# A change to a kernel

A Trainium2 kernel in raw Bass. Each change is traced through the code before it is run; then its result is given, and at the end why.

## The inputs

From the reference program:

~~~python
kernel_name = 'mk_dlrm_tower_d1_rec_r8_d5a166'
~~~

The reference program's inputs, by name, type and shape:

~~~text
dense_ctx: float32 [512, 16]
ids: int32 [512, 40]
tbl_0: float32 [125000, 64]
tbl_1: float32 [1000, 64]
tbl_2: float32 [1000, 64]
tbl_3: float32 [1250, 64]
tbl_4: float32 [1000, 64]
tbl_5: float32 [125000, 64]
tbl_6: float32 [12500, 64]
tbl_7: float32 [12500, 64]
tbl_8: float32 [12500, 64]
tbl_9: float32 [125000, 64]
tbl_10: float32 [12500, 64]
tbl_11: float32 [1000, 64]
tbl_12: float32 [1000, 64]
tbl_13: float32 [12500, 64]
tbl_14: float32 [1250, 64]
tbl_15: float32 [1250, 64]
tbl_16: float32 [1000, 64]
tbl_17: float32 [1000, 64]
tbl_18: float32 [1000, 64]
tbl_19: float32 [1250, 64]
tbl_20: float32 [12500, 64]
tbl_21: float32 [1000, 64]
tbl_22: float32 [1250, 64]
tbl_23: float32 [1250, 64]
tbl_24: float32 [1250, 64]
tbl_25: float32 [1250, 64]
tbl_26: float32 [1250, 64]
tbl_27: float32 [12500, 64]
tbl_28: float32 [1000, 64]
tbl_29: float32 [1250, 64]
tbl_30: float32 [1000, 64]
tbl_31: float32 [1000, 64]
tbl_32: float32 [1000, 64]
tbl_33: float32 [1250, 64]
tbl_34: float32 [1250, 64]
tbl_35: float32 [1250, 64]
tbl_36: float32 [1250, 64]
tbl_37: float32 [1250, 64]
tbl_38: float32 [1250, 64]
tbl_39: float32 [1000, 64]
W_top1: float32 [796, 512]
b_top1: float32 [512]
W_top2: float32 [512, 256]
b_top2: float32 [256]
W_top3: float32 [256, 1]
L0_rec_W: float32 [780, 64, 64]
~~~

## The kernel

This version passes the check below. Lines that stand in the diff are not repeated here, as marked.

~~~python
from contextlib import ExitStack
import numpy as np
import concourse.bass as bass
from concourse import mybir
F32 = mybir.dt.float32
F32R = mybir.dt.float32r
I32 = mybir.dt.int32
ALU = mybir.AluOpType
ACT = mybir.ActivationFunctionType
P = 128
B, F, D = 512, 40, 64
BT = B // P
NPAIR = F // 2
ND = 16
N1, N2 = 512, 256
SEL_ROWS = 32
BANK_TILES = 64
CHUNK_STEPS = 8
SLOTS = 2 * CHUNK_STEPS
RAW, HL, STAT = 3, 2, 3
XB = 3
TR = 125
# ... lines 23 to 49 stand in the diff
    return bank, q, i // across
def z_groups():
    groups, n = [], 0
    while n < NT:
        w = 4 if n // BANK_TILES < NBANK - 1 else 3
        groups.append(list(range(n, n + w)))
        n += w
    return groups
GROUPS = z_groups()
def build(nc, dense_t, ids, ids_t, tables, w_pairs, w1_main, w1_last, w1_dense, b1, w2, b2, w3, out):
    with ExitStack() as ctx:
        def sb(name, shape, dt=F32):
            return ctx.enter_context(nc.sbuf_tensor(name, shape, dt))
        def ps(name, shape):
            return ctx.enter_context(nc.psum_tensor(name, shape, F32))
        def sem(name):
            return ctx.enter_context(nc.semaphore(name))
        idx = sb("idx", [P, BT, F], I32)
        rows = sb("rows", [P, F * BT * D])
        rows_v = rows[:, :].rearrange("p (k q c d) -> p k q c d", k=NPAIR, q=BT, c=2)
        V = sb("V", [P, NPAIR, B])
        VX = sb("VX", [P, 2, B])
        xs = sb("xs", [P, 2, 2, B], F32R)
        X = sb("X", [P, XB, 2, 2, B], F32R)
        wraw = sb("wraw", [P, RAW, SLOTS * D])
        wh = sb("wh", [P, HL, SLOTS * D], F32R)
# ... lines 76 to 93 stand in the diff
        RMAX = max(max(v) for v in PER.values())
        assert all(tables[2 * k + c].shape[0] == TR * PER[k][c] for k in PICKED for c in range(2))
        tab = rows[:, 0:2 * 2 * RMAX * D].rearrange("p (i c n) -> p i c n", i=2, c=2)
        idb = rows[:, 2 * 2 * RMAX * D:2 * 2 * RMAX * D + 4 * B].bitcast(I32).rearrange("p (i c b) -> p i c b", i=2, c=2)
        picked_under = -(-(4 * RMAX * D + 4 * B) // (2 * BT * D))
        one = zT[:, 0:2 * UNITS, :].rearrange("p (u c) b -> p u c b", c=2)
        row0 = sb("row0", [P, 2 * len(PICKED)])
        U = [ps(f"U{i}", [P, 2, B]) for i in range(UB)]
        zp = ps("zp", [P, B])
        T = ps("T", [P, B])
        ids_in = sem("ids_in")
        small_in = sem("small_in")
        w_mlp_in = sem("w_mlp_in")
        ident0, ident_ready = sem("ident0"), sem("ident_ready")
        sel0, sel_ready = sem("sel0"), sem("sel_ready")
        w1_zeroed = sem("w1_zeroed")
        rows_in = [sem(f"rows_in{k}") for k in range(NPAIR)]
        transposed = sem("transposed")
        v_saved, t_saved = sem("v_saved"), sem("t_saved")
        vx_in = sem("vx_in")
        x_low = sem("x_low")
        x_in = [sem(f"x_in{i}") for i in range(XB)]
        row0_ready = sem("row0_ready")
        table_in = [sem(f"table_in{i}") for i in range(2)]
        one_made, one_used = sem("one_made"), sem("one_used")
        raw_in = [sem(f"raw_in{i}") for i in range(RAW)]
        w_high, w_low = sem("w_high"), sem("w_low")
# ... lines 121 to 155 stand in the diff
        @block.gpsimd
        def _(pool):
            pool.memset(ident[:, :], 0.0).then_inc(ident0, 1)
            pool.wait_ge(ident0, 1)
            pool.affine_select(out=ident[:, :], in_=ident[:, :], compare_op=ALU.not_equal, fill=1.0, base=0,
                               pattern=[[-1, P]], channel_multiplier=1).then_inc(ident_ready, 1)
            for i, (k, c) in enumerate((k, c) for k in PICKED for c in range(2)):
                pool.iota(row0[0:TR, i:i + 1], [[0, 1]], base=0, channel_multiplier=PER[k][c],
                          allow_small_or_imprecise_dtypes=True).then_inc(row0_ready, 1)
            pool.wait_ge(ids_in, 16)
            for k in reversed(range(NPAIR)):
                if k in PICKED:
                    continue
                if k == picked_under - 1:
                    pool.wait_ge(one_used, n_units)
                for f in (2 * k, 2 * k + 1):
                    for q in range(BT):
# ... lines 173 to 180 stand in the diff
                i = PICKED.index(k)
                if i >= 2:
                    sp.wait_ge(one_used, units_before[PICKED[i - 1]])
                for c in range(2):
                    sp.dma_start(tab[0:TR, i % 2, c, 0:PER[k][c] * D],
                                 tables[2 * k + c].rearrange("(p r) d -> p (r d)", p=TR)).then_inc(table_in[i % 2], 16)
                sp.dma_start(idb[0:TR, i % 2], ids_t[2 * k:2 * k + 2, :].partition_broadcast(TR)
                             ).then_inc(table_in[i % 2], 16)
            load_tables(PICKED[0])
            sp.dma_start(idx[:, :, :], ids.rearrange("(q p) f -> p q f", p=P)).then_inc(ids_in, 16)
            def load_raw(j):
                if j >= RAW:
                    sp.wait_ge(w_low, j - RAW + 1)
                    sp.wait_ge(w_placed, 4 * (j - RAW + 1))
                sp.dma_start(wraw[:, j % RAW, :], w_pairs[j]).then_inc(raw_in[j % RAW], 16)
            def spread_pair(k):
                a = arrival(k)
                sp.wait_ge(t_saved, a + 1)
                sp.wait_ge(x_low, a + 1)
                if a >= XB:
                    sp.wait_ge(u_done, last_step_of[k + XB] + 1)
                for c in range(2):
                    for half in range(2):
                        sp.dma_start(X[half * D:(half + 1) * D, a % XB, c].bitcast(F32),
                                     xs[c * D:(c + 1) * D, a % 2].bitcast(F32)).then_inc(x_in[a % XB], 16)
# ... lines 206 to 212 stand in the diff
            for j in range(RAW):
                load_raw(j)
            load_tables(PICKED[1])
# ... lines 216 to 222 stand in the diff
                    if x == PICKED[1]:
                        load_tables(PICKED[2])
                    spread_pair(x)
                if what == "B" and x % 2:
                    place_pairs(x // 2)
# ... lines 228 to 238 stand in the diff
            sp.wait_ge(y_out, 16)
        @block.scalar
        def _(act):
            def split_high(j):
                act.wait_ge(raw_in[j % RAW], 16 * (j // RAW + 1))
# ... lines 244 to 260 stand in the diff
                nc.scalar.copy(V[:, k, :], T[:, :]).then_inc(v_saved, 1)
                if a >= 2:
                    act.wait_ge(x_in[(a - 2) % XB], 64 * ((a - 2) // XB + 1))
                nc.scalar.copy(xs[:, a % 2, 0, :], T[:, :]).then_inc(t_saved, 1)
# ... lines 265 to 287 stand in the diff
                save_z(saved)
                saved += 1
            act.wait_ge(small_in, 64)
            for n in range(N1 // P):
                act.wait_ge(h_done, n + 1)
                nc.scalar.activation(h1[:, n, :], U[n // 2][:, n % 2, :], ACT.Relu,
                                     bias=b1_sb[:, n:n + 1]).then_inc(h_saved, 1)
            for n in range(N2 // P):
                act.wait_ge(h_done, N1 // P + n + 1)
                nc.scalar.activation(h2[:, n, :], U[2][:, n, :], ACT.Relu,
                                     bias=b2_sb[:, n:n + 1]).then_inc(h_saved, 1)
            act.wait_ge(y_done, 1)
            nc.scalar.copy(y_sb[0:1, :], T[0:1, :]).then_inc(y_saved, 1)
        @block.vector
        def _(dve):
            def split_low(j):
                dve.wait_ge(w_high, j + 1)
                if j >= HL:
                    dve.wait_ge(w_placed, 4 * (j - HL + 1))
                nc.vector.tensor_tensor(wl[:, j % HL, :], wraw[:, j % RAW, :], wh[:, j % HL, :].bitcast(F32),
                                        ALU.subtract).then_inc(w_low, 1)
            def split_pair(k):
                a = arrival(k)
# ... lines 311 to 331 stand in the diff
                    last = nc.vector.tensor_tensor(p[:, 1, :], u[:, 1, :], VX[:, 0, :], ALU.mult)
                else:
                    m = names[0][1]
                    last = nc.vector.tensor_tensor(p[:, :, :], u[:, :, :],
                                                   V[:, m:m + 1, :].broadcast_to([P, 2, B]), ALU.mult)
                last.then_inc(mult_done, 1)
            nc.vector.memset(sel[:, :], 0.0).then_inc(sel0, 1)
            dve.wait_ge(sel0, 1)
            for q in range(2):
                nc.vector.memset(sel[q * D:(q + 1) * D, SEL_ROWS - 2 + q:SEL_ROWS - 1 + q], 1.0).then_inc(sel_ready, 1)
            def select(k):
                i = PICKED.index(k)
                dve.wait_ge(table_in[i % 2], 48 * (i // 2 + 1))
                if i == 0:
                    dve.wait_ge(row0_ready, 2 * len(PICKED))
                for t in range(max(PER[k])):
                    unit = units_before[k] + t
                    if unit >= UNITS:
                        dve.wait_ge(one_used, unit - UNITS + 1)
                    for c in range(2):
                        if t < PER[k][c]:
                            nc.vector.tensor_scalar(one[0:TR, unit % UNITS, c, :], idb[0:TR, i % 2, c, :],
                                                    row0[0:TR, 2 * i + c:2 * i + c + 1], float(t),
                                                    ALU.subtract, ALU.is_equal).then_inc(one_made, 1)
            waiting = []
            for what, x in order:
                if what == "T":
                    if x in PICKED:
                        select(x)
                    if x == PICKED[0]:
                        for j in range(2):
# ... lines 363 to 374 stand in the diff
        @block.tensor
        def _(pe):
            def transposes(k):
# ... lines 378 to 383 stand in the diff
                        pe.wait_ge(one_made, made_before[k] + sum(min(t + 1, r) for r in PER[k]))
                        for c in range(2):
                            if t < PER[k][c]:
                                last = nc.tensor.matmul(T[c * D:(c + 1) * D, :],
                                                        tab[0:TR, PICKED.index(k) % 2, c, t * D:(t + 1) * D],
                                                        one[0:TR, unit % UNITS, c, :],
                                                        start=t == 0, stop=t == PER[k][c] - 1)
                        last.then_inc(one_used, 1)
                        if t == max(PER[k]) - 1:
                            pe.wait_ge(one_used, unit + 1)
                            nc.tensor.nop().then_inc(transposed, 1)
                    return
                if a == 1:
                    pe.wait_ge(ident_ready, 1)
                pe.wait_ge(rows_in[k], 2 * BT * 16)
                for q in range(BT):
                    last = nc.tensor.transpose(T[:, q * P:(q + 1) * P],
# ... lines 401 to 425 stand in the diff
                    pe.wait_ge(z_saved, bank)
                for n in tiles:
                    _, q, r = z_place(n)
                    s, c = TILES[n]
                    of_quadrant = [m for m in range(bank * BANK_TILES, min(NT, (bank + 1) * BANK_TILES))
# ... lines 431 to 437 stand in the diff
            for what, x in order:
                if what == "T":
# ... lines 440 to 463 stand in the diff
                        pe.wait_ge(h_saved, b + 1)
                    last = nc.tensor.matmul(U[2][:, n, :], w2_sb[:, b, n * P:(n + 1) * P], h1[:, b, :],
                                            start=b == 0, stop=b == N1 // P - 1)
                last.then_inc(h_done, 1)
            pe.wait_ge(t_saved, NPAIR)
            for b in range(N2 // P):
                pe.wait_ge(h_saved, N1 // P + b + 1)
                last = nc.tensor.matmul(T[0:1, :], w3_sb[:, b:b + 1], h2[:, b, :], start=b == 0,
                                        stop=b == N2 // P - 1)
            last.then_inc(y_done, 1)
def laid_out(inputs):
    W = np.asarray(inputs["L0_rec_W"])
# ... lines 476 to 500 stand in the diff
        "ids": np.asarray(inputs["ids"]),
        "ids_t": np.asarray(inputs["ids"]).T,
        **{f"tbl_{f}": np.asarray(inputs[f"tbl_{f}"]) for f in range(F)},
        "w_pairs": w_pairs,
        "w1_main": W1[main].transpose(1, 0, 2),
        "w1_last": W1[last],
        "w1_dense": W1[F * (F - 1) // 2:],
        "b1": np.asarray(inputs["b_top1"]).reshape(N1 // P, P).T,
        "w2": W2.reshape(N1 // P, P, N2).transpose(1, 0, 2),
        "b2": np.asarray(inputs["b_top2"]).reshape(N2 // P, P).T,
        "w3": np.asarray(inputs["W_top3"]).reshape(N2 // P, P).T,
    }
def kernel(**inputs):
    import concourse.bacc as bacc
    from concourse.bass_utils import run_bass_kernel_spmd
    nc = bacc.Bacc("TRN2", target_bir_lowering=False, num_devices=1)
    arrays, aps = {}, {}
    for name, a in laid_out(inputs).items():
        a = np.ascontiguousarray(a)
        arrays[f"in_{name}"] = a
        aps[name] = nc.dram_tensor(f"in_{name}", a.shape, mybir.dt.from_np(a.dtype), kind="ExternalInput").ap()
    out = nc.dram_tensor("out_y", (B, 1), F32, kind="ExternalOutput").ap()
    tables = [aps.pop(f"tbl_{f}") for f in range(F)]
    build(nc, tables=tables, out=out, **aps)
    r = run_bass_kernel_spmd(nc, [arrays], core_ids=[0])
    return r.results[0]["out_y"]
~~~

## The check

Each version is built for the chip and then run in the instruction-level simulator with its race detector on. The run must end, and the outputs must be finite and agree with the reference within bounds. A version can fail by a data race, a semaphore race, a deadlock, NaN or inf, wrong values, a read of memory that it has not written, or a refusal by the build. The simulator fills memory that was never written with NaN and refuses most reads of bytes that still belong to an earlier tile.

## Change 1, to the kernel above

~~~diff
--- before.py
+++ after.py
@@ -23,27 +23,79 @@
 PICKED = [19, 17, 15]
 UNITS = 3
 UB, PB = 3, 4
+ROW_GROUPS = 8
+ROW_SETS = [(12, 14, 16, 18), (8, 9, 10, 11)]
+ROW_FIRST_BLOCK = 9
+ROW_SPACING = 4
+PLACE_AT_ONCE = 1
+ROW_SLACK = 1
+POOL_FROM, POOL_TAKES, POOL_EVERY = 66, 1, 2
+class Step:
+    def __init__(self, k, tiles):
+        self.k, self.tiles = k, tiles
+        self.group = self.i = self.w = self.pairs = None
+        self.on_pool = False
 def plan():
-    blocks = []
+    weights, groups, earliest = [], 0, 0
     for k in reversed(range(NPAIR)):
-        steps = []
-        for m in reversed(range(k + 1, NPAIR)):
-            if k % 2 == 0 and m == k + 1:
-                steps.append([(2 * k, (2 * m, 2 * m + 1), ("pair", m)), (2 * k + 1, (2 * k, 2 * m), ("even", k // 2))])
+        def pair_step(m):
+            return Step(k, [(2 * k + c, (2 * m, 2 * m + 1), ("pair", m)) for c in range(2)])
+        ms = [m for m in reversed(range(k + 1, NPAIR)) if k % 2 or m != k + 1]
+        sets = [s for s in ROW_SETS if k <= ROW_FIRST_BLOCK and s[0] > k]
+        while ms:
+            n = len(weights)
+            if sets and groups < ROW_GROUPS and n % CHUNK_STEPS <= ROW_SLACK and n >= earliest:
+                for i, m in enumerate(sets.pop(0)):
+                    ms.remove(m)
+                    weights.append(pair_step(m))
+                    weights[-1].group, weights[-1].i = groups, i
+                for st in weights[n:]:
+                    st.pairs = [s.tiles[0][2][1] for s in weights[n:]]
+                groups, earliest = groups + 1, n + 4 * ROW_SPACING - 1
             else:
-                steps.append([(2 * k + c, (2 * m, 2 * m + 1), ("pair", m)) for c in range(2)])
+                kept = [m for s in sets for m in s] if groups < ROW_GROUPS else []
+                m = next((m for m in ms if m not in kept), ms[0])
+                sets = [s for s in sets if m not in s]
+                ms.remove(m)
+                weights.append(pair_step(m))
         if k % 2:
-            steps.append([(2 * k + 1, (2 * k - 1, 2 * k), ("odd", k // 2))])
-        blocks.append((k, steps))
-    return blocks
-BLOCKS = plan()
-STEPS = [(k, n, st) for k, steps in BLOCKS for n, st in enumerate(steps)]
-TILES = [(s, c) for s, (_, _, st) in enumerate(STEPS) for c in range(len(st))]
-NS, NT = len(STEPS), len(TILES)
+            weights.append(Step(k, [(2 * k + 1, (2 * k - 1, 2 * k), ("odd", k // 2))]))
+        else:
+            m = k + 1
+            weights.append(Step(k, [(2 * k, (2 * m, 2 * m + 1), ("pair", m)),
+                                    (2 * k + 1, (2 * k, 2 * m), ("even", k // 2))]))
+    assert groups == ROW_GROUPS
+    steps, rows, since = [], [], ROW_SPACING
+    for w, st in enumerate(weights):
+        st.w = w
+        if st.group is not None:
+            rows.append(st)
+        else:
+            steps.append(st)
+            since += 1
+        if rows and since >= ROW_SPACING:
+            steps.append(rows.pop(0))
+            since = 1
+    steps += rows
+    n = 0
+    for s, st in enumerate(steps):
+        if st.group is None and s >= POOL_FROM and all(kind[0] == "pair" for _, _, kind in st.tiles):
+            st.on_pool = n % POOL_EVERY < POOL_TAKES
+            n += 1
+    return weights, steps
+WEIGHTS, STEPS = plan()
+NS = len(STEPS)
+TILES = [(s, c) for s, st in enumerate(STEPS) if st.group is None for c in range(len(st.tiles))]
+NT = len(TILES)
 NCHUNK = NS // CHUNK_STEPS
+NROWBANK = ROW_GROUPS * 16 // P
 NBANK = -(-NT // BANK_TILES)
+NZ = NBANK + NROWBANK
 LAST = NT - (NBANK - 1) * BANK_TILES
-assert NS % CHUNK_STEPS == 0 and NT * 2 == F * (F - 1) // 2 and LAST % 3 == 0
+assert NS % CHUNK_STEPS == 0 and ROW_GROUPS * 16 % P == 0 and LAST % 3 == 0
+assert NT * 2 + ROW_GROUPS * 16 == F * (F - 1) // 2
+def z_index(bank):
+    return bank if bank < NBANK - 1 else NZ - 1
 def z_place(n):
     bank, i = divmod(n, BANK_TILES)
     q, across = (i % 4, 4) if bank < NBANK - 1 else (i % 3, 3)
@@ -76,18 +128,19 @@
         wl = sb("wl", [P, HL, SLOTS * D], F32R)
         wst = sb("wst", [P, STAT, SLOTS, 2 * D], F32R)
         prod = sb("prod", [P, PB, 2, B])
-        zT = sb("zT", [P, NBANK, B])
+        row_prod = sb("row_prod", [P, 2, B])
+        zT = sb("zT", [P, NZ, B])
+        zb = zT[:, NBANK - 1:NBANK - 1 + NROWBANK].rearrange("p n (q z) -> p n q z", q=BT)
         ident = sb("ident", [P, P])
         sel = sb("sel", [P, 2 * SEL_ROWS - 2])
         b1_sb = sb("b1_sb", [P, N1 // P])
         b2_sb = sb("b2_sb", [P, N2 // P])
         w3_sb = sb("w3_sb", [P, N2 // P])
         y_sb = sb("y_sb", [1, B])
-        mlp_fields = (NBANK * N1 + N1 // P * N2) // (BT * D)
-        mlp = rows[:, (F - mlp_fields) * BT * D:]
-        w1_sb = mlp[:, 0:NBANK * N1].rearrange("p (k n) -> p k n", k=NBANK)
-        w2_sb = mlp[:, NBANK * N1:].rearrange("p (k n) -> p k n", k=N1 // P)
-        mlp_pair = (F - mlp_fields) // 2
+        w1_sb = rows[:, 0:NZ * N1].rearrange("p (k n) -> p k n", k=NZ)
+        w2_sb = wraw[:, NCHUNK % RAW, :].rearrange("p (k n) -> p k n", k=N1 // P)
+        assert NZ * N1 <= min(min(s) for s in ROW_SETS) * 2 * BT * D and N1 // P * N2 == SLOTS * D
+        pool_u = rows[:, :].rearrange("p (k n) -> p k n", k=NPAIR)[:, 13:NPAIR:2, :]
         h1 = prod[:, 0:2].rearrange("p a c b -> p (a c) b")
         h2 = prod[:, 2]
         PER = {k: [tables[2 * k + c].shape[0] // TR for c in range(2)] for k in PICKED}
@@ -121,35 +174,69 @@
         w_placed = sem("w_placed")
         u_done = sem("u_done")
         mult_done = sem("mult_done")
+        u_copied, pool_done = sem("u_copied"), sem("pool_done")
+        row_mult, row_summed = sem("row_mult"), sem("row_summed")
+        r_transposed, r_saved = sem("r_transposed"), sem("r_saved")
         z_done = sem("z_done")
         z_saved = sem("z_saved")
         h_done, h_saved = sem("h_done"), sem("h_saved")
         y_done, y_saved, y_out = sem("y_done"), sem("y_saved"), sem("y_out")
+        last_step_of = {st.k: s for s, st in enumerate(STEPS)}
+        first_step_of = {st.k: s for s, st in reversed(list(enumerate(STEPS)))}
+        sum_steps = [s for s, st in enumerate(STEPS) if st.group is None]
+        row_steps = [s for s, st in enumerate(STEPS) if st.group is not None]
+        pool_steps = [s for s, st in enumerate(STEPS) if st.on_pool]
+        dve_steps = [s for s in sum_steps if not STEPS[s].on_pool]
+        sum_number = {s: i for i, s in enumerate(sum_steps)}
+        row_number = {s: i for i, s in enumerate(row_steps)}
+        pool_number = {s: i for i, s in enumerate(pool_steps)}
+        dve_number = {s: i for i, s in enumerate(dve_steps)}
+        last_step_of_chunk = {}
+        for s, st in enumerate(STEPS):
+            j = st.w // CHUNK_STEPS
+            last_step_of_chunk[j] = max(s, last_step_of_chunk.get(j, 0))
+        place_after = {max(CHUNK_STEPS * (j - 2) + 2, last_step_of_chunk.get(j - STAT, -1) + 1): j
+                       for j in range(2, NCHUNK)}
+        R_AT = 8
         order = [("T", NPAIR - 1), ("T", NPAIR - 2)]
-        s = 0
-        for k, steps in BLOCKS:
-            order.append(("B", k))
-            if k >= 2:
-                order.append(("T", k - 2))
-            for _ in steps:
-                order.append(("U", s))
-                s += 1
+        for s, st in enumerate(STEPS):
+            if s == first_step_of[st.k]:
+                order.append(("B", st.k))
+                if st.k >= 2:
+                    order.append(("T", st.k - 2))
+            order.append(("U", s))
+            for bank in range(NROWBANK):
+                if s == min(NS - 1, row_steps[len(row_steps) // NROWBANK * (bank + 1) - 1] + R_AT):
+                    order.append(("R", bank))
         units_before, made_before, n_units, n_made = {}, {}, 0, 0
         for k in PICKED:
             units_before[k], made_before[k] = n_units, n_made
             n_units += max(PER[k])
             n_made += sum(PER[k])
-        last_step_of = {}
-        for s, (k, _, _) in enumerate(STEPS):
-            last_step_of[k] = s
-        first_step_of = {k: last_step_of[k] - len(steps) + 1 for k, steps in BLOCKS}
         step_of_tile = [s for s, _ in TILES]
-        first_tile = {}
+        last_tile = {}
         for n, (s, c) in enumerate(TILES):
-            first_tile.setdefault(s, n)
+            last_tile[s] = n
         group_of_tile = {n: g for g, tiles in enumerate(GROUPS) for n in tiles}
         last_group_of_bank = {n // BANK_TILES: g for g, tiles in enumerate(GROUPS) for n in tiles}
-        Z_LAG = 2
+        Z_LAG, POOL_LAG = 2, 5
+        def summed_by(x):
+            g = 0
+            while g < len(GROUPS) and all(s + (POOL_LAG if STEPS[s].on_pool else Z_LAG) <= x
+                                          for s in {step_of_tile[n] for n in GROUPS[g]}):
+                g += 1
+            return g
+        def wait_u_read(engine, s):
+            if s in row_number:
+                engine.wait_ge(row_mult, 2 * (row_number[s] + 1))
+            elif s in pool_number:
+                engine.wait_ge(u_copied, pool_number[s] + 1)
+            else:
+                engine.wait_ge(mult_done, dve_number[s] + 1)
+        def wait_summed(engine, s):
+            n = sum_number[s] - PB
+            if n >= 0:
+                engine.wait_ge(z_done, group_of_tile[last_tile[sum_steps[n]]] + 1)
         def arrival(k):
             return NPAIR - 1 - k
         block = ctx.enter_context(nc.Block())
@@ -173,8 +260,14 @@
                         pool.indirect_dma_start(rows_v[:, k, q, f % 2, :], None, tables[f],
                                                 bass.IndirectOffsetOnAxis(ap=idx[:, q, f:f + 1], axis=0)
                                                 ).then_inc(rows_in[k], 16)
-            pool.wait_ge(transposed, arrival(mlp_pair) + 1)
-            pool.memset(w1_sb[0:96, NBANK - 1, :], 0.0).then_inc(w1_zeroed, 1)
+            pool.wait_ge(transposed, arrival(NZ - 1) + 1)
+            pool.memset(w1_sb[0:96, NZ - 1, :], 0.0).then_inc(w1_zeroed, 1)
+            for s in pool_steps:
+                i, m = pool_number[s], STEPS[s].tiles[0][2][1]
+                pool.wait_ge(u_copied, i + 1)
+                wait_summed(pool, s)
+                pool.tensor_tensor(prod[:, sum_number[s] % PB], pool_u[:, 2 * (i % 2):2 * (i % 2) + 2, :],
+                                   V[:, m:m + 1, :].broadcast_to([P, 2, B]), ALU.mult).then_inc(pool_done, 1)
         @block.sync
         def _(sp):
             def load_tables(k):
@@ -206,7 +299,8 @@
             def place_pairs(l):
                 sp.wait_ge(v_saved, arrival(2 * l) + 1)
                 if 2 * l + 2 < NPAIR:
-                    sp.wait_ge(mult_done, last_step_of[2 * l + 2] + 1)
+                    even = next(s for s in dve_steps if STEPS[s].tiles[-1][2] == ("even", l + 1))
+                    sp.wait_ge(mult_done, dve_number[even] + 1)
                 for i in range(2):
                     sp.dma_start(VX[0:D, i, :], V[i * D:(i + 1) * D, 2 * l, :]).then_inc(vx_in, 16)
                     sp.dma_start(VX[D:P, i, :], V[0:D, 2 * l + 1, :]).then_inc(vx_in, 16)
@@ -216,7 +310,7 @@
             sp.dma_start(b1_sb[:, :], b1).then_inc(small_in, 16)
             sp.dma_start(b2_sb[:, :], b2).then_inc(small_in, 16)
             sp.dma_start(w3_sb[:, :], w3).then_inc(small_in, 16)
-            sp.dma_start(zT[96:96 + ND, NBANK - 1, :], dense_t).then_inc(small_in, 16)
+            sp.dma_start(zT[96:96 + ND, NZ - 1, :], dense_t).then_inc(small_in, 16)
             load_raw(RAW)
             for what, x in order:
                 if what == "T":
@@ -228,11 +322,14 @@
                 if what == "U" and x % CHUNK_STEPS == 0 and x // CHUNK_STEPS + RAW + 1 < NCHUNK:
                     load_raw(x // CHUNK_STEPS + RAW + 1)
             sp.wait_ge(w1_zeroed, 1)
-            sp.dma_start(w1_sb[:, 0:NBANK - 1, :], w1_main).then_inc(w_mlp_in, 16)
+            sp.wait_ge(transposed, NPAIR)
+            sp.dma_start(w1_sb[:, 0:NZ - 1, :], w1_main).then_inc(w_mlp_in, 16)
             for q in range(3):
                 n = 2 * LAST // 3
-                sp.dma_start(w1_sb[32 * q:32 * q + n, NBANK - 1, :], w1_last[q]).then_inc(w_mlp_in, 16)
-            sp.dma_start(w1_sb[96:96 + ND, NBANK - 1, :], w1_dense).then_inc(w_mlp_in, 16)
+                sp.dma_start(w1_sb[32 * q:32 * q + n, NZ - 1, :], w1_last[q]).then_inc(w_mlp_in, 16)
+            sp.dma_start(w1_sb[96:96 + ND, NZ - 1, :], w1_dense).then_inc(w_mlp_in, 16)
+            sp.wait_ge(w_low, NCHUNK - RAW + 1)
+            sp.wait_ge(w_placed, 4 * (NCHUNK - RAW + 1))
             sp.dma_start(w2_sb, w2).then_inc(w_mlp_in, 16)
             sp.wait_ge(y_saved, 1)
             sp.dma_start(out.rearrange("b o -> o b"), y_sb[0:1, :]).then_inc(y_out, 16)
@@ -244,17 +341,22 @@
                 if j >= HL:
                     act.wait_ge(w_low, j - HL + 1)
                 nc.scalar.copy(wh[:, j % HL, :], wraw[:, j % RAW, :]).then_inc(w_high, 1)
-            def place(j, half, q, part):
+            def place(j, i):
+                q, high = i % 2, i < 2
+                if i == 0 and j >= STAT:
+                    act.wait_ge(u_done, last_step_of_chunk[j - STAT] + 1)
+                if i == 2:
+                    act.wait_ge(w_low, j + 1)
+                half = q if high else 1 - q
+                part = wraw[:, j % RAW, :] if high else wl[:, j % HL, :].bitcast(F32)
                 nc.scalar.copy(wst[half * D:(half + 1) * D, j % STAT, :, q * D:(q + 1) * D],
                                part[q * D:(q + 1) * D, :].rearrange("p (t e) -> p t e", e=D)).then_inc(w_placed, 1)
-            def place_weights(j):
-                if j >= STAT:
-                    act.wait_ge(u_done, CHUNK_STEPS * (j - STAT + 1))
-                for q in range(2):
-                    place(j, q, q, wraw[:, j % RAW, :])
-                act.wait_ge(w_low, j + 1)
-                for q in range(2):
-                    place(j, 1 - q, q, wl[:, j % HL, :].bitcast(F32))
+            def copy_u(s):
+                i = pool_number[s]
+                act.wait_ge(u_done, s + 1)
+                if i >= 2:
+                    act.wait_ge(pool_done, i - 1)
+                nc.scalar.copy(pool_u[:, 2 * (i % 2):2 * (i % 2) + 2, :], U[s % UB][:, :, :]).then_inc(u_copied, 1)
             def save_transposes(k):
                 a = arrival(k)
                 act.wait_ge(transposed, a + 1)
@@ -265,23 +367,30 @@
             def save_z(bank):
                 act.wait_ge(z_done, last_group_of_bank[bank] + 1)
                 n = P if bank < NBANK - 1 else 96
-                nc.scalar.copy(zT[0:n, bank, :], zp[0:n, :]).then_inc(z_saved, 1)
+                nc.scalar.copy(zT[0:n, z_index(bank), :], zp[0:n, :]).then_inc(z_saved, 1)
             for j in range(2):
                 split_high(j)
             for j in range(2):
-                place_weights(j)
-            g, saved = 0, 0
+                for i in range(4):
+                    place(j, i)
+            saved, placing = 0, []
             for what, x in order:
                 if what == "T":
                     save_transposes(x)
+                elif what == "R":
+                    act.wait_ge(r_transposed, x + 1)
+                    nc.scalar.copy(zT[:, NBANK - 1 + x, :], T[:, :]).then_inc(r_saved, 1)
                 elif what == "U":
+                    if x in pool_number:
+                        copy_u(x)
                     if x % CHUNK_STEPS == 0 and x // CHUNK_STEPS + 2 < NCHUNK:
                         split_high(x // CHUNK_STEPS + 2)
-                    if x % CHUNK_STEPS == 2 and x // CHUNK_STEPS + 2 < NCHUNK:
-                        place_weights(x // CHUNK_STEPS + 2)
-                    while g < len(GROUPS) and step_of_tile[GROUPS[g][-1]] <= x - Z_LAG:
-                        g += 1
-                    while saved < NBANK - 1 and last_group_of_bank[saved] < g:
+                    if x in place_after:
+                        placing += [(place_after[x], i) for i in range(4)]
+                    for _ in range(PLACE_AT_ONCE):
+                        if placing:
+                            place(*placing.pop(0))
+                    while saved < NBANK - 1 and last_group_of_bank[saved] < summed_by(x):
                         save_z(saved)
                         saved += 1
             while saved < NBANK:
@@ -311,21 +420,36 @@
                 dve.wait_ge(t_saved, a + 1)
                 nc.vector.tensor_tensor(xs[:, a % 2, 1, :], V[:, k, :], xs[:, a % 2, 0, :].bitcast(F32),
                                         ALU.subtract).then_inc(x_low, 1)
+            def multiply_rows(s):
+                st, i = STEPS[s], row_number[s]
+                m, dm = st.pairs[0], st.pairs[1] - st.pairs[0]
+                bank, at = divmod(16 * st.group + 8 * (st.i // 2), P)
+                dve.wait_ge(u_done, s + 1)
+                for q in range(2):
+                    if i:
+                        dve.wait_ge(row_summed, 2 * i - 1 + q)
+                    nc.vector.tensor_tensor(row_prod[:, q, :].rearrange("p (k n) -> p k n", k=4),
+                                            U[s % UB][:, q, :].rearrange("p (k n) -> p k n", k=4),
+                                            rows_v[:, m:m + 3 * dm + 1:dm, 2 * (st.i % 2) + q].rearrange(
+                                                "p k c d -> p k (c d)"), ALU.mult).then_inc(row_mult, 1)
+                for q in range(2):
+                    dve.wait_ge(row_mult, 2 * i + q + 1)
+                    nc.vector.tensor_reduce(zb[:, bank, 2 * (st.i % 2) + q, at:at + 8],
+                                            row_prod[:, q, :].rearrange("p (n e) -> p n e", e=D),
+                                            mybir.AxisListType.X, ALU.add).then_inc(row_summed, 1)
             def multiply(s):
-                k, n, st = STEPS[s]
-                names = [kind for _, _, kind in st]
+                st = STEPS[s]
+                names = [kind for _, _, kind in st.tiles]
                 dve.wait_ge(u_done, s + 1)
-                if s >= PB:
-                    old = s - PB
-                    dve.wait_ge(z_done, group_of_tile[first_tile[old] + len(STEPS[old][2]) - 1] + 1)
+                wait_summed(dve, s)
                 pairs = [m for name, m in names if name == "pair"]
                 if pairs:
                     dve.wait_ge(v_saved, arrival(min(pairs)) + 1)
                 for name, l in names:
                     if name != "pair":
                         dve.wait_ge(vx_in, 64 * (NPAIR // 2 - l))
-                p, u = prod[:, s % PB], U[s % UB]
-                if len(st) == 1:
+                p, u = prod[:, sum_number[s] % PB], U[s % UB]
+                if len(names) == 1:
                     last = nc.vector.tensor_tensor(p[:, 0, :], u[:, 0, :], VX[:, 1, :], ALU.mult)
                 elif names[1][0] == "even":
                     nc.vector.tensor_tensor(p[:, 0, :], u[:, 0, :], V[:, names[0][1], :], ALU.mult)
@@ -363,12 +487,15 @@
                             split_low(j)
                     waiting.append((x, 1))
                 elif what == "U":
-                    multiply(x)
+                    if x in row_number:
+                        multiply_rows(x)
+                    elif x in dve_number:
+                        multiply(x)
                     if x % CHUNK_STEPS == 0 and x // CHUNK_STEPS + 2 < NCHUNK:
                         split_low(x // CHUNK_STEPS + 2)
                     waiting = [(k, n - 1) for k, n in waiting]
                 due = [k for k, n in waiting if n < 0 or k >= NPAIR - 2
-                       or what == "U" and x == last_step_of[STEPS[x][0]]]
+                       or what == "U" and x == last_step_of[STEPS[x].k]]
                 for k in due:
                     split_pair(k)
                 waiting = [(k, n) for k, n in waiting if k not in due]
@@ -378,6 +505,8 @@
                 a = arrival(k)
                 if a:
                     pe.wait_ge(t_saved, a)
+                if r_before[k]:
+                    pe.wait_ge(r_saved, r_before[k])
                 if k in PICKED:
                     for t in range(max(PER[k])):
                         unit = units_before[k] + t
@@ -401,25 +530,54 @@
                                                rows_v[:, k, q, :, :].rearrange("p c d -> p (c d)"), ident[:, :])
                 last.then_inc(transposed, 1)
             def products(s):
-                k, n, st = STEPS[s]
-                a = arrival(k)
-                chunk = s // CHUNK_STEPS
-                if s % CHUNK_STEPS == 0:
-                    pe.wait_ge(w_placed, 4 * (chunk + 1))
-                if n == 0:
+                st = STEPS[s]
+                k, a, chunk = st.k, arrival(st.k), st.w // CHUNK_STEPS
+                pe.wait_ge(w_placed, 4 * (chunk + 1))
+                if s == first_step_of[k]:
                     pe.wait_ge(x_in[a % XB], 64 * (a // XB + 1))
                 if s >= UB:
-                    pe.wait_ge(mult_done, s - UB + 1)
-                for c, (centre, _, _) in enumerate(st):
-                    slot = 2 * (s % CHUNK_STEPS) + c
-                    for part in range(2):
-                        last = nc.tensor.matmul(U[s % UB][:, c, :], wst[:, chunk % STAT, slot, :],
-                                                X[:, a % XB, centre % 2, part, :], start=part == 0, stop=part == 1)
+                    wait_u_read(pe, s - UB)
+                if st.group is None:
+                    for c, (centre, _, _) in enumerate(st.tiles):
+                        slot = 2 * (st.w % CHUNK_STEPS) + c
+                        for part in range(2):
+                            last = nc.tensor.matmul(U[s % UB][:, c, :], wst[:, chunk % STAT, slot, :],
+                                                    X[:, a % XB, centre % 2, part, :], start=part == 0, stop=part == 1)
+                else:
+                    c = st.i // 2
+                    first = 2 * ((st.w - st.i) % CHUNK_STEPS) + c
+                    for i in range(2):
+                        q = 2 * (st.i % 2) + i
+                        for part in range(2):
+                            last = nc.tensor.matmul(U[s % UB][:, i, :], X[:, a % XB, c, part, q * P:(q + 1) * P],
+                                                    wst[:, chunk % STAT, first:first + 7:2, :],
+                                                    start=part == 0, stop=part == 1)
                 last.then_inc(u_done, 1)
+            def transpose_rows(bank):
+                pe.wait_ge(row_summed, 2 * len(row_steps) // NROWBANK * (bank + 1))
+                pe.wait_ge(t_saved, t_before[bank])
+                if bank:
+                    pe.wait_ge(r_saved, bank)
+                for q in range(BT):
+                    last = nc.tensor.transpose(T[:, q * P:(q + 1) * P], zb[:, bank, q, :], ident[:, :])
+                last.then_inc(r_transposed, 1)
+            t_before, r_before, n_t, n_r = {}, {}, 0, 0
+            for what, x in order:
+                if what == "T":
+                    r_before[x] = n_r
+                    n_t += 1
+                elif what == "R":
+                    t_before[x] = n_t
+                    n_r += 1
             def sums(g):
                 tiles = GROUPS[g]
                 bank = tiles[0] // BANK_TILES
-                pe.wait_ge(mult_done, step_of_tile[tiles[-1]] + 1)
+                of_dve = [dve_number[step_of_tile[n]] for n in tiles if step_of_tile[n] in dve_number]
+                of_pool = [pool_number[step_of_tile[n]] for n in tiles if step_of_tile[n] in pool_number]
+                if of_dve:
+                    pe.wait_ge(mult_done, max(of_dve) + 1)
+                if of_pool:
+                    pe.wait_ge(pool_done, max(of_pool) + 1)
                 if g == 0:
                     pe.wait_ge(sel_ready, 2)
                 if tiles[0] % BANK_TILES == 0 and bank:
@@ -431,7 +589,7 @@
                                    if z_place(m)[1] == q]
                     last = nc.tensor.matmul(zp[SEL_ROWS * q:SEL_ROWS * (q + 1), :],
                                             sel[:, SEL_ROWS - 2 - 2 * r:2 * SEL_ROWS - 2 - 2 * r],
-                                            prod[:, s % PB, c, :], start=n == of_quadrant[0],
+                                            prod[:, sum_number[s] % PB, c, :], start=n == of_quadrant[0],
                                             stop=n == of_quadrant[-1])
                 last.then_inc(z_done, 1)
             g = 0
@@ -440,24 +598,28 @@
                     transposes(x)
                 elif what == "U":
                     products(x)
-                    while g < len(GROUPS) and step_of_tile[GROUPS[g][-1]] <= x - Z_LAG:
+                    while g < summed_by(x):
                         sums(g)
                         g += 1
+                elif what == "R":
+                    transpose_rows(x)
             while g < len(GROUPS):
                 sums(g)
                 g += 1
             pe.wait_ge(w_mlp_in, 16 * 6)
             pe.wait_ge(small_in, 64)
             pe.wait_ge(z_saved, NBANK - 1)
-            pe.wait_ge(mult_done, NS)
+            pe.wait_ge(r_saved, NROWBANK)
+            for s in range(NS - UB, NS):
+                wait_u_read(pe, s)
             for n in range(N1 // P):
-                for b in range(NBANK - 1):
+                for b in range(NZ - 1):
                     nc.tensor.matmul(U[n // 2][:, n % 2, :], w1_sb[:, b, n * P:(n + 1) * P], zT[:, b, :],
                                      start=b == 0, stop=False)
             pe.wait_ge(z_saved, NBANK)
             for n in range(N1 // P):
-                nc.tensor.matmul(U[n // 2][:, n % 2, :], w1_sb[0:96 + ND, NBANK - 1, n * P:(n + 1) * P],
-                                 zT[0:96 + ND, NBANK - 1, :], start=False, stop=True).then_inc(h_done, 1)
+                nc.tensor.matmul(U[n // 2][:, n % 2, :], w1_sb[0:96 + ND, NZ - 1, n * P:(n + 1) * P],
+                                 zT[0:96 + ND, NZ - 1, :], start=False, stop=True).then_inc(h_done, 1)
             for n in range(N2 // P):
                 for b in range(N1 // P):
                     if n == 0:
@@ -476,25 +638,30 @@
     number = {pair: n for n, pair in enumerate(zip(*np.triu_indices(F, k=1)))}
     zeros = np.zeros((D, D), W.dtype)
     w = [[[zeros, zeros] for _ in range(SLOTS)] for _ in range(NCHUNK)]
-    order = []
-    for n, (s, c) in enumerate(TILES):
-        centre, partners, _ = STEPS[s][2][c]
-        for q, j in enumerate(partners):
-            p = number[(min(centre, j), max(centre, j))]
-            w[s // CHUNK_STEPS][2 * (s % CHUNK_STEPS) + c][q] = W[p] if centre < j else W[p].T
-            order.append(p)
+    product = {}
+    for st in WEIGHTS:
+        for c, (centre, partners, _) in enumerate(st.tiles):
+            for q, j in enumerate(partners):
+                p = number[(min(centre, j), max(centre, j))]
+                w[st.w // CHUNK_STEPS][2 * (st.w % CHUNK_STEPS) + c][q] = W[p] if centre < j else W[p].T
+                product[st.w, c, q] = p
     w_pairs = np.array(w).transpose(0, 2, 3, 1, 4).reshape(NCHUNK, P, SLOTS * D)
     W1 = np.asarray(inputs["W_top1"])
-    main = np.zeros((NBANK - 1, P), np.int64)
+    main = np.zeros((NZ - 1, P), np.int64)
     last = np.zeros((3, 2 * LAST // 3), np.int64)
-    for n in range(NT):
+    for n, (s, c) in enumerate(TILES):
         bank, q, r = z_place(n)
         for half in range(2):
-            p = order[2 * n + half]
             if bank < NBANK - 1:
-                main[bank, SEL_ROWS * q + 2 * r + half] = p
+                main[bank, SEL_ROWS * q + 2 * r + half] = product[STEPS[s].w, c, half]
             else:
-                last[q, 2 * r + half] = p
+                last[q, 2 * r + half] = product[STEPS[s].w, c, half]
+    for st in WEIGHTS:
+        if st.group is not None:
+            for c in range(2):
+                for half in range(2):
+                    bank, at = divmod(16 * st.group + 8 * c + 2 * st.i + half, P)
+                    main[NBANK - 1 + bank, at] = product[st.w, c, half]
     W2 = np.asarray(inputs["W_top2"])
     return {
         "dense_t": np.asarray(inputs["dense_ctx"]).T,
~~~

### Trace

1. Hunks in order.
   - `plan()` now yields `WEIGHTS` (weight order) and `STEPS` (issue order), with row groups and `on_pool`.
   - `zT` gets NZ banks. `row_prod`, `zb`, `pool_u` are added. `w1_sb` moves to `rows[0:NZ*N1]` and `w2_sb` to a `wraw` slot.
   - New semaphores: `u_copied`, `pool_done`, `row_mult`, `row_summed`, `r_transposed`, `r_saved`. New helpers: `summed_by`, `wait_u_read`, `wait_summed`.
   - Pool gains multiplies into `prod`. Sync changes its VX wait and MLP loads. Scalar spreads `place`, adds `copy_u` and copies T at "R".
   - Vector gains `multiply_rows`. Tensor gains row matmuls and `transpose_rows`, and its U and sum waits change. `laid_out` is reindexed.

2. Counts. Weights before block 9 total 50. Block 9 takes m=19,17,15,13,11,10 as w50-55, and n=56 opens group 0 (w56-59, `earliest` 71). w60 is the odd step, and block 8 is w61-71 with no group. Block 7 opens group 1 at w72 (`earliest` 87). Block 6 takes w85,86,87, then group 2 at w88-91, then w92-96, with the even step at w97. Continuing: groups at 104, 120, 136, 152, 168. That makes 8, so the assert holds. NS=200, NT=390-64=326, NBANK=6, NROWBANK=1, NZ=7, LAST=6, and 652+128=780.

3. Issue order. A row step is released after three others, so row steps sit at s=56,60,...,180. Samples: s81-83 = w82-84, s84 = w75, s85-87 = w85-87, s88 = w88, s89-91 = w92-94, s92 = w89, s93-95 = w95-97, s96 = w90, s97 = w98.

4. Memory. `w1_sb` is 3584 columns, pairs 0-6, and the assert bound is 4096. The memset waits for pair 6's transpose and `w1_main` for `transposed, NPAIR`. `pool_u` is pairs 13,15,17,19, none in `ROW_SETS`. Scalar has already passed `transposed` for 13 and 15, which closes old reads, tab and idb included. `w2_sb` is 1024 elements in slot 25%3=1, last used by chunk 22, and it waits `w_placed` 92. All close.

5. Row maths. `lhsT` is X [128,128]; the moving operand is four slots of 128, 512 columns, one bank. Groups start at w%8=0, so `first:first+7:2` stays in one chunk. The reduce gives eight values at `16*group+8*c`, matching `main` at `8*c+2*st.i+half`. `row_prod` reuse waits `row_summed` 2i-1+q, which is exact. `zb` bank 0 is zT bank 5, formerly `one`; those reads precede `u_done`. The tensor_tensor has one PSUM input, as the Trainium skill's PSUM page requires.

6. Weight placing. Is a `place_after` key lost? Keys run 58, 69, 74, 85, 90, 101, 106, 117, ..., 181: distinct and rising. Chunk 10 is first used at s78 and placed at 69-72; chunk 24 is used near 192 and placed at 181-184. `split_low(14)` at s96 needs chunk 12, placed at 85-88. Closed.

7. X and SP. `spread_pair(6)` at s58 waits for `last_step_of[9]`=68. Raw chunk 11 was requested at s56, so SP's stall starves nothing up to 68. Spread 3 at s97 waits for s100, and raw for that span is loaded too. Closed.

8. Pool operands. Multiplies read `pool_u` and V and write `prod`, all SBUF, so GpSimd's ban on PSUM is kept. Slot reuse in `copy_u` waits `pool_done` i-1. Closed.

9. Which steps are on Pool? From s66, every even-numbered pure pair step: 66, 69, [71 even skipped], 73, 75, 78, 81, [83 single skipped], 85, 87, 90, 93. s94 is on DVE, and s95 (w97, kinds pair and even) is on DVE as well.

10. Can `wait_summed` and the U ring block each other? Steps 0-83 contain 77 sum steps with 7 single-tile ones, hence 147 tiles. So s85 has tiles 147,148; s86 149,150; s87 151,152; s89 153,154; s90 155,156; s91 157,158; s93 159,160. Groups start at multiples of 4 here, so group 39 is tiles 156-159: s90's second, s91's two and s93's first.

11. DVE at s95. The sum steps run 90,91,93,94,95, so `n = sum_number[s] - PB` names s90, whose `last_tile` is 156, group 39. `multiply(95)` therefore waits `z_done >= 40` before its product and its `mult_done`.

12. PE side. `summed_by(x)` needs `s + (POOL_LAG if STEPS[s].on_pool else Z_LAG) <= x` for every step of the group. s93 is on Pool, so 93+5=98. At x=97 group 39 is excluded; it is issued at x=98, after `products(x)`.

13. `products(98)` executes `wait_u_read(pe, s - UB)` before its matmuls, with s-UB=95. s95 is in `dve_number`, so PE waits for `mult_done` of s95. That increment comes only after the `z_done >= 40` of step 11, which is queued behind this wait on PE.

14. Can anything else break it? Only `sums` increments `z_done`, and only `multiply` increments `mult_done`. PE's order is fixed by the code, and DVE cannot skip s95. Pool's product for s93 may finish, yet its sum sits behind the blocked wait. The cycle holds on every schedule.

15. Do earlier places escape? In the even-parity span before s82 a group is two whole steps. A Pool step at sum number n-3 then frees at s+5, whose product waits only for s+2, before s_n. For s93 itself the dependency is s90 with 87, 89 in group 38, summed at x=95, needing s92 read by DVE. DVE at s91 needs s87's last tile 152, group 38 too (152-155): s90 on Pool gives x=95, and products(95) waits for s92, a row step on DVE. DVE must pass s91 first, and s91 waits for `group_of_tile[last_tile[...]]` of n-4.

16. Resolving that: the sum steps are 85,86,87,89,90,91, so n-4 for s91 is s86, last tile 150, group 37 (148-151). Its steps are 85, 86, 87, and Pool s87 gives x=92, whose product waits for s89. DVE s89 depends on s85's predecessor: 83,85,86,87,89 gives s83, tile 146, group 36 (144-147), which needs Pool s85, so x=90 and a read of s87, copied by Scalar. Closed; the s87 remark of step 15 was wrong. The first blocked place is s95.

17. Later places: "R" after s188 waits `row_summed` 64 = 2*32 and `t_saved` 20, and copying T over zb follows `r_transposed`. These are sound but never reached.

18. Weighing: memory, layout and races close, whereas steps 11-13 form a certain cycle between PE at step 98 and DVE at step 95. It appears where the even step shifts the Pool alternation while tile numbering is odd. The forecast is a deadlock.

Verdict before the run: it deadlocks (chance of passing: 4 in 100).

### Result

The version deadlocked.

~~~text
DeadlockException: Deadlock detected!
simulate(): machine quiescent with 14 timeline(s) still parked — deadlock:
  Core 0: PE waits for DVE, DVE waits for PE.
  Core 0: PE is stuck at I-3341 (Matmult, kernel.py:544): mult_done (Sem148) is 75 and must be >= 76. DVE I-1947 (TensorTensor, kernel.py:456) would add 1, but comes 2 instructions after I-1945, where DVE is stuck; 44 more instructions would add to it.
  Core 0: DVE is stuck at I-1945 (EventSemaphore, just before kernel.py:455): z_done (Sem155) is 39 and must be >= 40. PE I-3350 (Matmult, kernel.py:590) would add 1, but comes 8 instructions after I-3341, where PE is stuck; 42 more instructions would add to it.
  Core 0: ACT is stuck at I-1142 (EventSemaphore, just before kernel.py:359): u_done (Sem147) is 98 and must be >= 100. PE I-3344 (Matmult, kernel.py:544) would add 1, but comes 3 instructions after I-3341, where PE is stuck; 101 more instructions would add to it.
  Core 0: SP is stuck at I-833 (DMACopy, kernel.py:305): mult_done (Sem148) is 75 and must be >= 76. DVE I-1947 (TensorT
~~~

## Trying a fix

Steps 11 to 13 found this. PE's mult_done 76 is its wait for s95 in products(98); DVE's z_done 40 is group 39, which POOL_LAG = 5 puts behind that wait. Lag 4 issues the group after products(97), covering every such place. The SP line is cut.

~~~diff
--- before.py
+++ after.py
@@ -220,5 +220,5 @@
         group_of_tile = {n: g for g, tiles in enumerate(GROUPS) for n in tiles}
         last_group_of_bank = {n // BANK_TILES: g for g, tiles in enumerate(GROUPS) for n in tiles}
-        Z_LAG, POOL_LAG = 2, 5
+        Z_LAG, POOL_LAG = 2, 4
         def summed_by(x):
             g = 0
~~~

A group awaited by sum step n reaches at most step n-2, at least two positions earlier. With lag 4 its sums follow products no later than n's position plus 2, before PE needs n's read. PE now waits for pool_done one step sooner, but Pool's own needed group is older. Scalar's save_z uses the same summed_by. The remaining risk is a fault after step 98 that the deadlock hid, chiefly in the row transpose or tail. Chance of passing: 85 in 100.

The patched version passed the check.

The pass confirms that lag 4 removes the cycle, and that no fault behind step 98 failed the check; the patched version was not run on a chip. It cures the fault, since the sum is now queued ahead of the blocking wait. It gives up one step of slack for every group whose Pool step sets its time, and keeps the Pool multiplies and row groups. No other place needs mending.

## Why change 1 failed

The rule comes from the code, and the message confirms it: PE issues in program order, so a sum that frees a `prod` slot must precede any PE wait on the multiply that needs that slot. Before the change every group used `Z_LAG` = 2, shorter than the `UB` = 3 ring, with all multiplies on DVE. A chip would be expected to hang likewise (not run): the Trainium skill's page "Debugging Trainium Hangs" names an unsatisfiable set of semaphore waits as a usual cause.

The trace in hindsight. The trace's forecast was right, and steps 11 to 13 decided it. Step 15 is false at "DVE at s91 needs s87's last tile 152": s91 has `sum_number` 82, so its wait names number 78, which is s86, last tile 150, group 37. Step 16 corrected this itself. The failing run settles that PE got through every product before step 98. It did not reach the later places of step 17; the patched version ran through them and passed. No deciding step rested on left-out lines.

To carry over. When a slot-freeing sum is delayed behind a slower engine's work on an in-order engine, find by number, for each slot reuse, the position at which the sum is issued and the first wait in that queue on the multiply that needs the slot; the sum must come first. The lag alone does not decide it, since lag 4 is longer than the `UB` = 3 ring and passes: what counts is the latest position among the group's steps, each plus its own lag. Places where tile groups straddle steps or the engine alternation is broken need a count of their own.
